# A change to a kernel

A Trainium2 kernel in raw Bass. Each change is traced through the code before it is run; then its result is given, and at the end why.

## The inputs

The reference program's inputs, by name, type and shape:

~~~text
dense_ctx: float32 [2048, 16]
ids: int32 [2048, 40]
tbl_0: float32 [1000, 32]
tbl_1: float32 [1250, 32]
tbl_2: float32 [1000, 32]
tbl_3: float32 [12500, 32]
tbl_4: float32 [1000, 32]
tbl_5: float32 [125000, 32]
tbl_6: float32 [12500, 32]
tbl_7: float32 [1000, 32]
tbl_8: float32 [1000, 32]
tbl_9: float32 [12500, 32]
tbl_10: float32 [12500, 32]
tbl_11: float32 [1000, 32]
tbl_12: float32 [125000, 32]
tbl_13: float32 [1000, 32]
tbl_14: float32 [125000, 32]
tbl_15: float32 [1250, 32]
tbl_16: float32 [125000, 32]
tbl_17: float32 [1250, 32]
tbl_18: float32 [1000, 32]
tbl_19: float32 [1250, 32]
tbl_20: float32 [1000, 32]
tbl_21: float32 [125000, 32]
tbl_22: float32 [125000, 32]
tbl_23: float32 [1000, 32]
tbl_24: float32 [12500, 32]
tbl_25: float32 [125000, 32]
tbl_26: float32 [1000, 32]
tbl_27: float32 [12500, 32]
tbl_28: float32 [1250, 32]
tbl_29: float32 [12500, 32]
tbl_30: float32 [1250, 32]
tbl_31: float32 [1000, 32]
tbl_32: float32 [1000, 32]
tbl_33: float32 [1000, 32]
tbl_34: float32 [1000, 32]
tbl_35: float32 [1250, 32]
tbl_36: float32 [1000, 32]
tbl_37: float32 [1250, 32]
tbl_38: float32 [1000, 32]
tbl_39: float32 [1250, 32]
W_top1: float32 [796, 512]
b_top1: float32 [512]
W_top2: float32 [512, 256]
b_top2: float32 [256]
W_top3: float32 [256, 1]
L0_rec_W: float32 [780, 32, 32]
~~~

## The kernel

This version passes the check below.

~~~python
from contextlib import ExitStack
import numpy as np
import concourse.bass as bass
from concourse import mybir
F32 = mybir.dt.float32
F32R = mybir.dt.float32r
I32 = mybir.dt.int32
ACT = mybir.ActivationFunctionType
ALU = mybir.AluOpType
PART = 128
BATCH, FIELDS, EMB, DENSE = 2048, 40, 32, 16
HID1, HID2 = 512, 256
CHUNK = 512
CHUNKS = BATCH // CHUNK
Q = PART // EMB
GROUPS = FIELDS // Q
GATHERS = CHUNK // EMB
SLOTS = 5
PAIRS = FIELDS * (FIELDS - 1) // 2
WCOLS = PAIRS * EMB
BLOCK = WCOLS // Q
PIECE = 480
PIECES = BLOCK // PIECE
LOADS = [(0, 2), (2, 5), (5, 8), (8, PIECES)]
QUADS = GROUPS * (GROUPS + 1) // 2
PER_KT = PART // (Q * Q)
KT = -(-QUADS // PER_KT)
DENSE_ROW = Q * (PER_KT - 1)
M1, M2 = HID1 // PART, HID2 // PART
TRANSPOSE, SPLIT, STACK, MLP, REDUCE = "transpose", "split", "stack", "mlp", "reduce"
STEPS = [(TRANSPOSE, 0, Q + 2), (SPLIT, 0, Q + 1)] + [(STACK, f, Q - f) for f in range(Q)]
CONSTS = 4 + 5 * Q
LAYERS = [(KT, M1), (M1, M2), (M2, 1)]
MLP_OUTS = M1 + M2 + 1
MLP_STEPS = [(layer_, m_, k_) for layer_, (ins_, outs_) in enumerate(LAYERS)
             for m_ in range(outs_) for k_ in range(ins_)]
MLP_PACE = [6, 5, 3, 4, 3, 3, 2, 2, 2, 2, 2, 2, 2]
def mlp_out(layer, m):
    return sum(outs for _, outs in LAYERS[:layer]) + m
def wait(engine, semaphore, count):
    if not (isinstance(count, int) and count <= 0):
        engine.wait_ge(semaphore, count)
def weight_col(i, j):
    return (i * (i - 1) // 2 + j) * EMB
def quads_of(g):
    for c in range(g + 1):
        yield g * (g + 1) // 2 + c, c
def steps_of(g, n, c, last):
    if last and g == GROUPS - 1:
        return []
    return [(what, f) for what, f, ahead in STEPS if c == max(g + 1 - ahead, 0)]
def tensor_steps(g, n, c, last, with_mlp):
    stacks = [(what, f) for what, f in steps_of(g, n, c, last) if what == STACK]
    mlp = []
    if with_mlp and n < len(MLP_PACE):
        done = sum(MLP_PACE[:n])
        mlp = [(MLP, step) for step in MLP_STEPS[done:done + MLP_PACE[n]]]
    for at, step in enumerate(stacks):
        yield step
        yield from mlp[at:at + 1]
    if n:
        yield REDUCE, n - 1
    yield from mlp[len(stacks):]
def tiles_of(g, c):
    for r in reversed(range(Q)):
        v = Q if c < g else r
        if v:
            yield r, v
def tile_span(kt, r):
    there = []
    for g in range(GROUPS):
        for n, c in quads_of(g):
            if n // PER_KT == kt and r in [x for x, _ in tiles_of(g, c)]:
                there.append(n)
    return there[0], there[-1]
def build(nc, ids, bases, table, dense, wt, w1, b1, w2, b2, w3, out):
    ctx = ExitStack()
    with ctx:
        def sb(name, shape, dt=F32):
            return ctx.enter_context(nc.sbuf_tensor(name, shape, dt))
        def sem(name):
            return ctx.enter_context(nc.semaphore(name))
        weights = sb("weights", [PART, WCOLS + EMB], F32R)
        rows = sb("rows", [PART, SLOTS, CHUNK])
        eT = sb("eT", [PART, GROUPS, CHUNK])
        hi = sb("hi", [PART, CHUNK], F32R)
        lo = sb("lo", [PART, CHUNK], F32R)
        stacks = sb("stacks", [PART, 2 * Q, CHUNK], F32R)
        prods = sb("prods", [PART, 2, Q, CHUNK])
        zs = sb("zs", [PART, KT, CHUNK])
        h1s = sb("h1s", [PART, M1 - 1, CHUNK])
        w1s = sb("w1s", [PART, KT, HID1])
        w2s = sb("w2s", [PART, M1, HID2])
        w3s = sb("w3s", [PART, M2])
        b1s = sb("b1s", [PART, M1])
        b2s = sb("b2s", [PART, M2])
        idx_all = sb("idx_all", [PART, GROUPS, CHUNKS, GATHERS], I32)
        idx = sb("idx", [PART, GROUPS, GATHERS], I32)
        base = sb("base", [PART, GROUPS], I32)
        place = sb("place", [PART, Q, PART + EMB], F32R)
        select = sb("select", [PART, EMB + DENSE_ROW])
        ident = zs[:, 0, 0:PART]
        raw = [prods[:, j // Q, j % Q, 0:PIECE] for j in range(2 * Q)]
        raw += [zs[:, 1 + j, 0:PIECE] for j in range(PIECES - 2 * Q)]
        w_place = stacks[:, 0:2, :].rearrange("p a n -> p (a n)")[:, 0:Q * (PART + 2 * EMB)]
        w_place = w_place.rearrange("p (q n) -> p q n", q=Q)
        w_hi = [stacks[:, 2 + 2 * j, 0:PIECE] for j in range(3)]
        w_lo = [stacks[:, 3 + 2 * j, 0:PIECE] for j in range(3)]
        h1_parts = [h1s[:, m, :] for m in range(M1 - 1)] + [zs[:, 3, :]]
        h2_parts = [zs[:, 4 + m, :] for m in range(M2)]
        y_row = zs[0:1, KT - 1, :]
        tps = ctx.enter_context(nc.psum_tensor("tps", [PART, Q, CHUNK], F32))
        zps = ctx.enter_context(nc.psum_tensor("zps", [PART, CHUNK], F32))
        stack_ps = ctx.enter_context(nc.psum_tensor("stack_ps", [PART, 2, CHUNK], F32))
        mlp_ps = ctx.enter_context(nc.psum_tensor("mlp_ps", [PART, CHUNK], F32))
        w_banks = [[tps[:, r, 0:PIECE] for r in range(Q)],
                   [zps[:, 0:PIECE], stack_ps[:, 0, 0:PIECE], stack_ps[:, 1, 0:PIECE], mlp_ps[:, 0:PIECE]]]
        between_banks = [mlp_ps[:, :]] * MLP_OUTS
        last_banks = [tps[:, m, :] for m in range(M1)] + [stack_ps[:, m, :] for m in range(M2)] + [zps[:, :]]
        ids_loaded = sem("ids_loaded")
        ids_based = sem("ids_based")
        idx_copied = [sem(f"idx_copied{g}") for g in range(GROUPS)]
        rows_gathered = [sem(f"rows_gathered{s}") for s in range(SLOTS)]
        slot_open = sem("slot_open")
        w_loaded = [sem(f"w_loaded{s}") for s in range(len(LOADS))]
        w_hi_split = sem("w_hi_split")
        w_lo_split = sem("w_lo_split")
        w_stacked = sem("w_stacked")
        w_act_drained = sem("w_act_drained")
        w_dve_drained = sem("w_dve_drained")
        ident_built = sem("ident_built")
        consts_built = sem("consts_built")
        mlp_loaded = sem("mlp_loaded")
        dense_loaded = sem("dense_loaded")
        transposed = sem("transposed")
        hi_split = sem("hi_split")
        lo_split = sem("lo_split")
        stack_filled = sem("stack_filled")
        stack_drained = sem("stack_drained")
        mlp_filled = sem("mlp_filled")
        mlp_drained = sem("mlp_drained")
        t_filled = sem("t_filled")
        multiplied = sem("multiplied")
        reduced = sem("reduced")
        z_drained = sem("z_drained")
        y_stored = sem("y_stored")
        block = ctx.enter_context(nc.Block())
        @block.sync
        def _(sp):
            sp.dma_start(idx_all[:], ids).then_inc(ids_loaded, 16)
            sp.dma_start(base[:], bases).then_inc(ids_loaded, 16)
            for (a, b), loaded in zip(LOADS, w_loaded):
                if b <= 2 * Q:
                    dst = prods[:, :, :, 0:PIECE].rearrange("p a r n -> p (a r) n")[:, a:b, :]
                else:
                    dst = zs[:, 1 + a - 2 * Q:1 + b - 2 * Q, 0:PIECE]
                sp.dma_start(dst, wt[:, a:b, :]).then_inc(loaded, 16)
            sp.wait_ge(ids_based, GROUPS)
            with sp.Fori(1, CHUNKS) as t:
                for g in range(GROUPS):
                    sp.wait_ge(rows_gathered[g % SLOTS], (t * (GROUPS // SLOTS) + (g // SLOTS - 1)) * (16 * GATHERS))
                    sp.dma_start(idx[:, g, :], idx_all[:, g, bass.ds(t, 1), :]).then_inc(idx_copied[g], 16)
        @block.gpsimd
        def _(pool):
            pool.memset(ident, 0.0).then_inc(ident_built, 1)
            pool.wait_ge(ident_built, 1)
            pool.affine_select(out=ident, in_=ident, compare_op=ALU.not_equal, fill=1.0, base=0,
                               pattern=[[-1, PART]], channel_multiplier=1).then_inc(ident_built, 1)
            def gather(g, row_ids):
                for m in range(GATHERS):
                    pool.indirect_dma_start(
                        rows[:, g % SLOTS, m * EMB:(m + 1) * EMB], None, table,
                        bass.IndirectOffsetOnAxis(ap=row_ids[:, m:m + 1], axis=0),
                    ).then_inc(rows_gathered[g % SLOTS], 16)
            for g in range(GROUPS):
                pool.wait_ge(ids_based, g + 1)
                if g >= SLOTS:
                    pool.wait_ge(transposed, g - SLOTS + 1)
                gather(g, idx_all[:, g, 0, :])
            with pool.Fori(1, CHUNKS) as t:
                for g in range(GROUPS):
                    pool.wait_ge(idx_copied[g], t * 16)
                    pool.wait_ge(transposed, t * GROUPS + (g - SLOTS + 1))
                    pool.sem_inc(slot_open, 1)
                    gather(g, idx[:, g, :])
        @block.scalar
        def _(act):
            for dst, src in ((w1s, w1), (w2s, w2), (w3s, w3), (b1s, b1), (b2s, b2)):
                act.dma_start(dst[:], src).then_inc(mlp_loaded, 16)
            def split_raw(j):
                load = [a <= j < b for a, b in LOADS].index(True)
                act.wait_ge(w_loaded[load], 16)
                wait(act, w_stacked, Q * (j - 2))
                act.activation(w_hi[j % 3], raw[j], ACT.Copy).then_inc(w_hi_split, 1)
            split_raw(0)
            split_raw(1)
            for j in range(PIECES):
                for r in range(Q // 2):
                    act.wait_ge(w_stacked, Q * j + r + 1)
                    at = r * BLOCK + j * PIECE
                    act.activation(weights[:, at:at + PIECE], w_banks[j % 2][r], ACT.Copy).then_inc(w_act_drained, 1)
                if j + 2 < PIECES:
                    split_raw(j + 2)
            def split_hi(t, g):
                act.wait_ge(transposed, t * GROUPS + (g + 1))
                wait(act, stack_filled, (t * GROUPS + g) * Q)
                act.activation(hi[:, :], eT[:, g % GROUPS, :], ACT.Copy).then_inc(hi_split, 1)
            def drain_stack(t, g, f):
                act.wait_ge(stack_filled, (t * GROUPS + g) * Q + (f + 1))
                act.activation(stacks[:, g % 2 * Q + f, :], stack_ps[:, f % 2, :], ACT.Copy).then_inc(stack_drained, 1)
            def drain_z(t, kt):
                act.wait_ge(reduced, t * QUADS + min((kt + 1) * PER_KT, QUADS))
                if kt < KT - 1:
                    act.activation(zs[:, kt, :], zps[:, :], ACT.Copy).then_inc(z_drained, 1)
                else:
                    wait(act, y_stored, t * 16)
                    for r in range(Q):
                        part = slice(EMB * r, EMB * r + DENSE_ROW)
                        last = act.activation(zs[part, kt, :], zps[part, :], ACT.Copy)
                    last.then_inc(z_drained, 1)
            def drain_mlp(t, banks, layer, m):
                out_tile = mlp_out(layer, m)
                act.wait_ge(mlp_filled, t * MLP_OUTS + (out_tile + 1))
                if layer < 2:
                    dst, bias = [(h1_parts, b1s), (h2_parts, b2s)][layer]
                    act.activation(dst[m], banks[out_tile], ACT.Relu, bias=bias[:, m:m + 1]).then_inc(mlp_drained, 1)
                else:
                    act.activation(y_row, banks[out_tile][0:1, :], ACT.Copy).then_inc(mlp_drained, 1)
                    act.wait_ge(mlp_drained, t * MLP_OUTS + MLP_OUTS)
                    act.dma_start(out[0:1, bass.ts(t, CHUNK)], y_row).then_inc(y_stored, 16)
            def chunk(t, first=False, last=False):
                for g in range(GROUPS):
                    for n, c in quads_of(g):
                        if (SPLIT, 0) in steps_of(g, n, c, last):
                            split_hi(t, g + 1)
                        for what, which in tensor_steps(g, n, c, last, not first):
                            if what == STACK:
                                drain_stack(t, g + 1, which)
                            if what == MLP and which[2] == LAYERS[which[0]][0] - 1:
                                drain_mlp(t - 1, between_banks, which[0], which[1])
                            if what == REDUCE and (which + 1) % PER_KT == 0:
                                drain_z(t, which // PER_KT)
                        if n == PER_KT:
                            for r in range(Q):
                                act.dma_start(zs[EMB * r + DENSE_ROW:EMB * (r + 1), KT - 1, :],
                                              dense[r * Q:(r + 1) * Q, bass.ts(t, CHUNK)]).then_inc(dense_loaded, 16)
                drain_z(t, KT - 1)
            act.wait_ge(mlp_loaded, 16 * 5)
            split_hi(0, 0)
            for f in range(Q):
                drain_stack(0, 0, f)
            chunk(0, first=True)
            with act.Fori(1, CHUNKS - 1) as t:
                chunk(t)
            chunk(CHUNKS - 1, last=True)
            for layer, (_, outs) in enumerate(LAYERS):
                for m in range(outs):
                    drain_mlp(CHUNKS - 1, last_banks, layer, m)
            act.wait_ge(y_stored, 16 * CHUNKS)
        @block.vector
        def _(dve):
            dve.wait_ge(ids_loaded, 32)
            for g in range(GROUPS):
                group = idx_all[:, g].rearrange("p t m -> p (t m)")
                dve.tensor_tensor(group, group, base[:, g:g + 1].to_broadcast([PART, CHUNKS * GATHERS]),
                                  ALU.add).then_inc(ids_based, 1)
            dve.memset(place[:, :, :].bitcast(F32), 0.0).then_inc(consts_built, 1)
            dve.memset(select[:, :], 0.0).then_inc(consts_built, 1)
            dve.memset(weights[:, WCOLS:].bitcast(F32), 0.0).then_inc(consts_built, 1)
            dve.memset(w_place.bitcast(F32), 0.0).then_inc(consts_built, 1)
            dve.wait_ge(consts_built, 4)
            dve.wait_ge(ident_built, 2)
            for r in range(Q):
                part = slice(EMB * r, EMB * (r + 1))
                dve.memset(select[part, DENSE_ROW + r:DENSE_ROW + r + 1], 1.0).then_inc(consts_built, 1)
                for to in (EMB, 3 * EMB):
                    dve.tensor_copy(place[part, r, to:to + EMB], ident[part, part]).then_inc(consts_built, 1)
                for to in (2 * EMB, 3 * EMB):
                    dve.tensor_copy(w_place[part, r, to:to + EMB], ident[part, part]).then_inc(consts_built, 1)
            def split_raw(j):
                dve.wait_ge(w_hi_split, j + 1)
                dve.tensor_tensor(w_lo[j % 3], raw[j], w_hi[j % 3].bitcast(F32), ALU.subtract).then_inc(w_lo_split, 1)
            split_raw(0)
            for j in range(PIECES):
                if j + 1 < PIECES:
                    split_raw(j + 1)
                for r in range(Q // 2, Q):
                    dve.wait_ge(w_stacked, Q * j + r + 1)
                    at = r * BLOCK + j * PIECE
                    dve.tensor_copy(weights[:, at:at + PIECE], w_banks[j % 2][r]).then_inc(w_dve_drained, 1)
            def transpose(t, g):
                slot = g % SLOTS
                dve.wait_ge(rows_gathered[slot], (t * (GROUPS // SLOTS) + (g // SLOTS + 1)) * (16 * GATHERS))
                dve.transpose(eT[:, g % GROUPS, :], rows[:, slot, :]).then_inc(transposed, 1)
            def split_lo(t, g):
                dve.wait_ge(hi_split, t * GROUPS + (g + 1))
                dve.tensor_tensor(lo[:, :], eT[:, g % GROUPS, :], hi[:, :].bitcast(F32),
                                  ALU.subtract).then_inc(lo_split, 1)
            def chunk(t, last=False):
                for g in range(GROUPS):
                    for n, c in quads_of(g):
                        for what, _ in steps_of(g, n, c, last):
                            if what == TRANSPOSE:
                                wait(dve, multiplied, t * (2 * QUADS) + 2 * n)
                                transpose(t, g + 1)
                            if what == SPLIT:
                                split_lo(t, g + 1)
                        if c == 0:
                            dve.wait_ge(transposed, t * GROUPS + (g + 1))
                        wait(dve, reduced, t * QUADS + max(n - 1, 0))
                        for pair in range(2):
                            dve.wait_ge(t_filled, t * (2 * QUADS) + (2 * n + pair + 1))
                            r0, nr, width = 2 * pair, 2, PART
                            if c == g:
                                r0, nr, width = (1, 1, EMB) if pair == 0 else (2, 2, 3 * EMB)
                            dve.tensor_tensor(prods[0:width, n % 2, r0:r0 + nr, :], tps[0:width, r0:r0 + nr, :],
                                              eT[0:width, c:c + 1, :].to_broadcast([width, nr, CHUNK]),
                                              ALU.mult).then_inc(multiplied, 1)
            dve.wait_ge(w_lo_split, PIECES)
            transpose(0, 0)
            split_lo(0, 0)
            chunk(0)
            with dve.Fori(1, CHUNKS - 1) as t:
                chunk(t)
            chunk(CHUNKS - 1, last=True)
        @block.tensor
        def _(pe):
            pe.wait_ge(consts_built, CONSTS)
            for j in range(PIECES):
                pe.wait_ge(w_lo_split, j + 1)
                wait(pe, w_act_drained, Q // 2 * (j - 1))
                wait(pe, w_dve_drained, Q // 2 * (j - 1))
                for r in range(Q):
                    pe.matmul(w_banks[j % 2][r], w_place[:, r, 2 * EMB:2 * EMB + PART], w_hi[j % 3],
                              start=True, stop=False)
                    pe.matmul(w_banks[j % 2][r], w_place[:, r, 0:PART], w_lo[j % 3],
                              start=False, stop=True).then_inc(w_stacked, 1)
            pe.wait_ge(w_act_drained, Q // 2 * PIECES)
            pe.wait_ge(w_dve_drained, Q // 2 * PIECES)
            def stack(t, g, f):
                if f == 0:
                    pe.wait_ge(lo_split, t * GROUPS + (g + 1))
                wait(pe, stack_drained, (t * GROUPS + g) * Q + (f - 1))
                pe.matmul(stack_ps[:, f % 2, :], place[:, f, EMB:EMB + PART], hi[:, :], start=True, stop=False)
                pe.matmul(stack_ps[:, f % 2, :], place[:, f, 0:PART], lo[:, :],
                          start=False, stop=True).then_inc(stack_filled, 1)
            def transform(t, g, n, c):
                if c == 0:
                    pe.wait_ge(stack_drained, (t * GROUPS + g) * Q + Q)
                there = [r for r, _ in tiles_of(g, c)]
                for pair in range(2):
                    wait(pe, multiplied, t * (2 * QUADS) + (2 * n - 1 + pair))
                    for r in (2 * pair, 2 * pair + 1):
                        if r in there:
                            at = weight_col(g * Q + r, c * Q)
                            last = pe.matmul(tps[:, r, :], weights[:, at:at + PART],
                                             stacks[:, (g % 2) * Q + r, :], start=True, stop=True)
                    last.then_inc(t_filled, 1)
            def reduce(t, n):
                g, c = [(g, c) for g in range(GROUPS) for at, c in quads_of(g) if at == n][0]
                kt, slot = n // PER_KT, n % PER_KT
                if slot == 0:
                    wait(pe, z_drained, t * KT + kt)
                pe.wait_ge(multiplied, t * (2 * QUADS) + (2 * n + 2))
                for r, v in tiles_of(g, c):
                    first, final = tile_span(kt, r)
                    at = DENSE_ROW - Q * slot
                    last = pe.matmul(zps[EMB * r:EMB * (r + 1), :],
                                     select[0:EMB * v, at:at + EMB], prods[0:EMB * v, n % 2, r, :],
                                     start=n == first, stop=n == final)
                last.then_inc(reduced, 1)
            def mlp(t, banks, layer, m, k):
                out_tile = mlp_out(layer, m)
                if layer == 0 and m == 0 and k == 0:
                    pe.wait_ge(dense_loaded, t * (16 * Q) + 16 * Q)
                    pe.wait_ge(z_drained, t * KT + KT)
                elif layer == 0 and k == 0 or layer == 1 and m > 0 and k == 0:
                    pe.wait_ge(mlp_drained, t * MLP_OUTS + out_tile)
                elif layer == 1 and m == 0:
                    pe.wait_ge(mlp_drained, t * MLP_OUTS + (k + 1 if k else M1))
                elif layer == 2 and k == 0:
                    pe.wait_ge(mlp_drained, t * MLP_OUTS + out_tile)
                w = [w1s, w2s][layer][:, k, m * PART:(m + 1) * PART] if layer < 2 else w3s[:, k:k + 1]
                x = [zs[:, k, :], h1_parts[k % M1], h2_parts[k % M2]][layer]
                dst = banks[out_tile] if layer < 2 else banks[out_tile][0:1, :]
                end = k == LAYERS[layer][0] - 1
                last = pe.matmul(dst, w, x, start=k == 0, stop=end)
                if end:
                    last.then_inc(mlp_filled, 1)
            def chunk(t, first=False, last=False):
                for g in range(GROUPS):
                    for n, c in quads_of(g):
                        transform(t, g, n, c)
                        for what, which in tensor_steps(g, n, c, last, not first):
                            if what == STACK:
                                stack(t, g + 1, which)
                            if what == REDUCE:
                                reduce(t, which)
                            if what == MLP:
                                mlp(t - 1, between_banks, *which)
                reduce(t, QUADS - 1)
            for f in range(Q):
                stack(0, 0, f)
            chunk(0, first=True)
            pe.wait_ge(mlp_loaded, 16 * 5)
            with pe.Fori(1, CHUNKS - 1) as t:
                chunk(t)
            chunk(CHUNKS - 1, last=True)
            for layer, (ins, outs) in enumerate(LAYERS):
                for m in range(outs):
                    for k in range(ins):
                        mlp(CHUNKS - 1, last_banks, layer, m, k)
def kernel(**inputs):
    import concourse.bacc as bacc
    from concourse.bass_utils import run_bass_kernel_spmd
    x = {name: np.asarray(a) for name, a in inputs.items()}
    ids = x["ids"].reshape(CHUNKS, GATHERS, EMB, GROUPS, Q).transpose(4, 2, 3, 0, 1)
    ids = ids.reshape(PART, GROUPS, CHUNKS, GATHERS)
    tables = [x[f"tbl_{f}"] for f in range(FIELDS)]
    first = np.cumsum([0] + [len(a) for a in tables[:-1]], dtype=np.int32)
    bases = np.repeat(first.reshape(GROUPS, Q).T, EMB, axis=0)
    number = {}
    for a in range(FIELDS):
        for b in range(a + 1, FIELDS):
            number[a, b] = len(number)
    order = [number[j, i] for i in range(FIELDS) for j in range(i)]
    wt = x["L0_rec_W"][order].transpose(2, 0, 1).reshape(EMB, Q, BLOCK)
    wt = wt.transpose(1, 0, 2).reshape(PART, PIECES, PIECE)
    w1 = np.zeros((KT, PART, HID1), x["W_top1"].dtype)
    for g in range(GROUPS):
        for n, c in quads_of(g):
            for r, v in tiles_of(g, c):
                for q in range(v):
                    row = number[c * Q + q, g * Q + r]
                    w1[n // PER_KT, EMB * r + Q * (n % PER_KT) + q] = x["W_top1"][row]
    for d in range(DENSE):
        w1[KT - 1, EMB * (d // Q) + DENSE_ROW + d % Q] = x["W_top1"][PAIRS + d]
    arrays = {
        "ids": ids,
        "bases": bases,
        "table": np.concatenate(tables),
        "dense": x["dense_ctx"].T,
        "wt": wt,
        "w1": w1.transpose(1, 0, 2),
        "b1": x["b_top1"].reshape(M1, PART).T,
        "w2": x["W_top2"].reshape(M1, PART, HID2).transpose(1, 0, 2),
        "b2": x["b_top2"].reshape(M2, PART).T,
        "w3": x["W_top3"].reshape(M2, PART).T,
    }
    arrays = {f"in_{name}": np.ascontiguousarray(a) for name, a in arrays.items()}
    nc = bacc.Bacc("TRN2", target_bir_lowering=False, num_devices=1)
    aps = {name: nc.dram_tensor(name, a.shape, mybir.dt.from_np(a.dtype), kind="ExternalInput").ap()
           for name, a in arrays.items()}
    out = nc.dram_tensor("out_y", (BATCH, 1), F32, kind="ExternalOutput").ap()
    build(nc, aps["in_ids"], aps["in_bases"], aps["in_table"], aps["in_dense"], aps["in_wt"],
          aps["in_w1"], aps["in_b1"], aps["in_w2"], aps["in_b2"], aps["in_w3"], out.rearrange("b o -> o b"))
    r = run_bass_kernel_spmd(nc, [arrays], core_ids=[0])
    return r.results[0]["out_y"]
~~~

## The check

Each version is built for the chip and then run in the instruction-level simulator with its race detector on. The run must end, and the outputs must be finite and agree with the reference within bounds. A version can fail by a data race, a semaphore race, a deadlock, NaN or inf, wrong values, a read of memory that it has not written, or a refusal by the build. The simulator fills memory that was never written with NaN and refuses most reads of bytes that still belong to an earlier tile.

## Change 1, to the kernel above

~~~diff
--- before.py
+++ after.py
@@ -10,31 +10,35 @@
 PART = 128
 BATCH, FIELDS, EMB, DENSE = 2048, 40, 32, 16
 HID1, HID2 = 512, 256
-CHUNK = 512
+CHUNK = 256
 CHUNKS = BATCH // CHUNK
 Q = PART // EMB
 GROUPS = FIELDS // Q
 GATHERS = CHUNK // EMB
-SLOTS = 5
 PAIRS = FIELDS * (FIELDS - 1) // 2
 WCOLS = PAIRS * EMB
 BLOCK = WCOLS // Q
 PIECE = 480
 PIECES = BLOCK // PIECE
 LOADS = [(0, 2), (2, 5), (5, 8), (8, PIECES)]
+RAW_PRODS = 8
+W_BUFS = 3
+BANK = 512
 QUADS = GROUPS * (GROUPS + 1) // 2
 PER_KT = PART // (Q * Q)
 KT = -(-QUADS // PER_KT)
 DENSE_ROW = Q * (PER_KT - 1)
 M1, M2 = HID1 // PART, HID2 // PART
 TRANSPOSE, SPLIT, STACK, MLP, REDUCE = "transpose", "split", "stack", "mlp", "reduce"
-STEPS = [(TRANSPOSE, 0, Q + 2), (SPLIT, 0, Q + 1)] + [(STACK, f, Q - f) for f in range(Q)]
+STEPS = [(TRANSPOSE, 0, 6), (SPLIT, 0, 5)] + [(STACK, p, 4 - p) for p in range(Q // 2)]
+COPY_Z_AT = PER_KT * (KT - 1) + 1
+PROD_SLOTS = 4
 CONSTS = 4 + 5 * Q
 LAYERS = [(KT, M1), (M1, M2), (M2, 1)]
 MLP_OUTS = M1 + M2 + 1
 MLP_STEPS = [(layer_, m_, k_) for layer_, (ins_, outs_) in enumerate(LAYERS)
              for m_ in range(outs_) for k_ in range(ins_)]
-MLP_PACE = [6, 5, 3, 4, 3, 3, 2, 2, 2, 2, 2, 2, 2]
+MLP_PACE = [0, 2, 2, 2, 2, 2] + [1] * 28
 def mlp_out(layer, m):
     return sum(outs for _, outs in LAYERS[:layer]) + m
 def wait(engine, semaphore, count):
@@ -66,6 +70,10 @@
         v = Q if c < g else r
         if v:
             yield r, v
+def reuse(n, slots):
+    if n >= slots:
+        return n - slots + 1
+    return max(last for last in range(QUADS) if last % slots == n % slots) + 1 - QUADS
 def tile_span(kt, r):
     there = []
     for g in range(GROUPS):
@@ -81,14 +89,18 @@
         def sem(name):
             return ctx.enter_context(nc.semaphore(name))
         weights = sb("weights", [PART, WCOLS + EMB], F32R)
-        rows = sb("rows", [PART, SLOTS, CHUNK])
+        rows = sb("rows", [PART, GROUPS, CHUNK])
         eT = sb("eT", [PART, GROUPS, CHUNK])
-        hi = sb("hi", [PART, CHUNK], F32R)
-        lo = sb("lo", [PART, CHUNK], F32R)
-        stacks = sb("stacks", [PART, 2 * Q, CHUNK], F32R)
-        prods = sb("prods", [PART, 2, Q, CHUNK])
-        zs = sb("zs", [PART, KT, CHUNK])
-        h1s = sb("h1s", [PART, M1 - 1, CHUNK])
+        hi = sb("hi", [PART, 2, CHUNK], F32R)
+        lo = sb("lo", [PART, 2, CHUNK], F32R)
+        stacks = sb("stacks", [PART, 2, Q, CHUNK], F32R)
+        prods = sb("prods", [PART, PROD_SLOTS, Q, CHUNK])
+        z_all = sb("z_all", [PART, 2 * KT - 1, CHUNK])
+        z_new = z_all[:, 0:KT - 1, :]
+        zs = z_all[:, KT - 1:, :]
+        h1s = sb("h1s", [PART, M1, CHUNK])
+        h2s = sb("h2s", [PART, M2, CHUNK])
+        y_row = sb("y_row", [1, CHUNK])
         w1s = sb("w1s", [PART, KT, HID1])
         w2s = sb("w2s", [PART, M1, HID2])
         w3s = sb("w3s", [PART, M2])
@@ -99,28 +111,31 @@
         base = sb("base", [PART, GROUPS], I32)
         place = sb("place", [PART, Q, PART + EMB], F32R)
         select = sb("select", [PART, EMB + DENSE_ROW])
-        ident = zs[:, 0, 0:PART]
-        raw = [prods[:, j // Q, j % Q, 0:PIECE] for j in range(2 * Q)]
-        raw += [zs[:, 1 + j, 0:PIECE] for j in range(PIECES - 2 * Q)]
-        w_place = stacks[:, 0:2, :].rearrange("p a n -> p (a n)")[:, 0:Q * (PART + 2 * EMB)]
+        w_parts = sb("w_parts", [PART, 2 * W_BUFS, PIECE], F32R)
+        w_hi = [w_parts[:, 2 * j, :] for j in range(W_BUFS)]
+        w_lo = [w_parts[:, 2 * j + 1, :] for j in range(W_BUFS)]
+        prods_flat = prods[:, :, :, :].rearrange("p a r n -> p (a r n)")
+        z_flat = z_all[:, :, :].rearrange("p k n -> p (k n)")
+        ident = z_flat[:, (2 * KT - 1) * CHUNK - PART:]
+        raw = [prods_flat[:, j * PIECE:(j + 1) * PIECE] for j in range(RAW_PRODS)]
+        raw += [z_flat[:, j * PIECE:(j + 1) * PIECE] for j in range(PIECES - RAW_PRODS)]
+        w_place = stacks[:, 0, :, :].rearrange("p a n -> p (a n)")[:, 0:Q * (PART + 2 * EMB)]
         w_place = w_place.rearrange("p (q n) -> p q n", q=Q)
-        w_hi = [stacks[:, 2 + 2 * j, 0:PIECE] for j in range(3)]
-        w_lo = [stacks[:, 3 + 2 * j, 0:PIECE] for j in range(3)]
-        h1_parts = [h1s[:, m, :] for m in range(M1 - 1)] + [zs[:, 3, :]]
-        h2_parts = [zs[:, 4 + m, :] for m in range(M2)]
-        y_row = zs[0:1, KT - 1, :]
-        tps = ctx.enter_context(nc.psum_tensor("tps", [PART, Q, CHUNK], F32))
-        zps = ctx.enter_context(nc.psum_tensor("zps", [PART, CHUNK], F32))
-        stack_ps = ctx.enter_context(nc.psum_tensor("stack_ps", [PART, 2, CHUNK], F32))
-        mlp_ps = ctx.enter_context(nc.psum_tensor("mlp_ps", [PART, CHUNK], F32))
-        w_banks = [[tps[:, r, 0:PIECE] for r in range(Q)],
-                   [zps[:, 0:PIECE], stack_ps[:, 0, 0:PIECE], stack_ps[:, 1, 0:PIECE], mlp_ps[:, 0:PIECE]]]
-        between_banks = [mlp_ps[:, :]] * MLP_OUTS
-        last_banks = [tps[:, m, :] for m in range(M1)] + [stack_ps[:, m, :] for m in range(M2)] + [zps[:, :]]
+        tps = ctx.enter_context(nc.psum_tensor("tps", [PART, 2, Q, CHUNK], F32))
+        zps = ctx.enter_context(nc.psum_tensor("zps", [PART, 2, BANK], F32))
+        stack_ps = ctx.enter_context(nc.psum_tensor("stack_ps", [PART, Q // 2, CHUNK], F32))
+        mlp_ps = ctx.enter_context(nc.psum_tensor("mlp_ps", [PART, BANK], F32))
+        t_banks = tps[:, :, :, :].rearrange("p a r n -> p (a r n)")
+        t_banks = [t_banks[:, at:at + BANK] for at in range(0, 2 * Q * CHUNK, BANK)]
+        stack_bank = stack_ps[:, :, :].rearrange("p a n -> p (a n)")
+        w_banks = [[bank[:, 0:PIECE] for bank in t_banks],
+                   [bank[:, 0:PIECE] for bank in (zps[:, 0], zps[:, 1], stack_bank, mlp_ps)]]
+        between_banks = [mlp_ps[:, 0:CHUNK]] * MLP_OUTS
+        last_banks = [bank[:, 0:CHUNK] for bank in t_banks + [stack_bank, mlp_ps, zps[:, KT % 2]]]
         ids_loaded = sem("ids_loaded")
         ids_based = sem("ids_based")
         idx_copied = [sem(f"idx_copied{g}") for g in range(GROUPS)]
-        rows_gathered = [sem(f"rows_gathered{s}") for s in range(SLOTS)]
+        rows_gathered = [sem(f"rows_gathered{g}") for g in range(GROUPS)]
         slot_open = sem("slot_open")
         w_loaded = [sem(f"w_loaded{s}") for s in range(len(LOADS))]
         w_hi_split = sem("w_hi_split")
@@ -143,6 +158,7 @@
         multiplied = sem("multiplied")
         reduced = sem("reduced")
         z_drained = sem("z_drained")
+        z_copied = sem("z_copied")
         y_stored = sem("y_stored")
         block = ctx.enter_context(nc.Block())
         @block.sync
@@ -150,15 +166,13 @@
             sp.dma_start(idx_all[:], ids).then_inc(ids_loaded, 16)
             sp.dma_start(base[:], bases).then_inc(ids_loaded, 16)
             for (a, b), loaded in zip(LOADS, w_loaded):
-                if b <= 2 * Q:
-                    dst = prods[:, :, :, 0:PIECE].rearrange("p a r n -> p (a r) n")[:, a:b, :]
-                else:
-                    dst = zs[:, 1 + a - 2 * Q:1 + b - 2 * Q, 0:PIECE]
+                flat, first = (prods_flat, 0) if b <= RAW_PRODS else (z_flat, RAW_PRODS)
+                dst = flat[:, (a - first) * PIECE:(b - first) * PIECE].rearrange("p (j n) -> p j n", n=PIECE)
                 sp.dma_start(dst, wt[:, a:b, :]).then_inc(loaded, 16)
             sp.wait_ge(ids_based, GROUPS)
             with sp.Fori(1, CHUNKS) as t:
                 for g in range(GROUPS):
-                    sp.wait_ge(rows_gathered[g % SLOTS], (t * (GROUPS // SLOTS) + (g // SLOTS - 1)) * (16 * GATHERS))
+                    sp.wait_ge(rows_gathered[g], t * (16 * GATHERS))
                     sp.dma_start(idx[:, g, :], idx_all[:, g, bass.ds(t, 1), :]).then_inc(idx_copied[g], 16)
         @block.gpsimd
         def _(pool):
@@ -169,18 +183,16 @@
             def gather(g, row_ids):
                 for m in range(GATHERS):
                     pool.indirect_dma_start(
-                        rows[:, g % SLOTS, m * EMB:(m + 1) * EMB], None, table,
+                        rows[:, g, m * EMB:(m + 1) * EMB], None, table,
                         bass.IndirectOffsetOnAxis(ap=row_ids[:, m:m + 1], axis=0),
-                    ).then_inc(rows_gathered[g % SLOTS], 16)
+                    ).then_inc(rows_gathered[g], 16)
             for g in range(GROUPS):
                 pool.wait_ge(ids_based, g + 1)
-                if g >= SLOTS:
-                    pool.wait_ge(transposed, g - SLOTS + 1)
                 gather(g, idx_all[:, g, 0, :])
             with pool.Fori(1, CHUNKS) as t:
                 for g in range(GROUPS):
                     pool.wait_ge(idx_copied[g], t * 16)
-                    pool.wait_ge(transposed, t * GROUPS + (g - SLOTS + 1))
+                    pool.wait_ge(transposed, t * GROUPS + (g + 1 - GROUPS))
                     pool.sem_inc(slot_open, 1)
                     gather(g, idx[:, g, :])
         @block.scalar
@@ -190,8 +202,8 @@
             def split_raw(j):
                 load = [a <= j < b for a, b in LOADS].index(True)
                 act.wait_ge(w_loaded[load], 16)
-                wait(act, w_stacked, Q * (j - 2))
-                act.activation(w_hi[j % 3], raw[j], ACT.Copy).then_inc(w_hi_split, 1)
+                wait(act, w_stacked, Q * (j - W_BUFS + 1))
+                act.activation(w_hi[j % W_BUFS], raw[j], ACT.Copy).then_inc(w_hi_split, 1)
             split_raw(0)
             split_raw(1)
             for j in range(PIECES):
@@ -203,31 +215,36 @@
                     split_raw(j + 2)
             def split_hi(t, g):
                 act.wait_ge(transposed, t * GROUPS + (g + 1))
-                wait(act, stack_filled, (t * GROUPS + g) * Q)
-                act.activation(hi[:, :], eT[:, g % GROUPS, :], ACT.Copy).then_inc(hi_split, 1)
-            def drain_stack(t, g, f):
-                act.wait_ge(stack_filled, (t * GROUPS + g) * Q + (f + 1))
-                act.activation(stacks[:, g % 2 * Q + f, :], stack_ps[:, f % 2, :], ACT.Copy).then_inc(stack_drained, 1)
+                wait(act, stack_filled, (t * GROUPS + g - 1) * (Q // 2))
+                act.activation(hi[:, g % 2, :], eT[:, g % GROUPS, :], ACT.Copy).then_inc(hi_split, 1)
+            def drain_stack(t, g, p):
+                act.wait_ge(stack_filled, (t * GROUPS + g) * (Q // 2) + (p + 1))
+                act.activation(stacks[:, g % 2, 2 * p:2 * p + 2, :], stack_ps[:, :, :], ACT.Copy).then_inc(stack_drained, 1)
             def drain_z(t, kt):
                 act.wait_ge(reduced, t * QUADS + min((kt + 1) * PER_KT, QUADS))
-                if kt < KT - 1:
-                    act.activation(zs[:, kt, :], zps[:, :], ACT.Copy).then_inc(z_drained, 1)
-                else:
-                    wait(act, y_stored, t * 16)
-                    for r in range(Q):
-                        part = slice(EMB * r, EMB * r + DENSE_ROW)
-                        last = act.activation(zs[part, kt, :], zps[part, :], ACT.Copy)
-                    last.then_inc(z_drained, 1)
+                wait(act, z_copied, t)
+                dst = z_new[:, kt, :] if kt < KT - 1 else zs[:, kt, :]
+                act.activation(dst, zps[:, kt % 2, 0:CHUNK], ACT.Copy).then_inc(z_drained, 1)
+            def copy_z(t):
+                act.wait_ge(z_drained, t * KT + (KT - 1))
+                act.activation(zs[:, 0:KT - 1, :], z_new, ACT.Copy).then_inc(z_copied, 1)
+            def finish_z(t):
+                drain_z(t, KT - 1)
+                act.wait_ge(z_drained, t * KT + KT)
+                for r in range(Q):
+                    act.dma_start(zs[EMB * r + DENSE_ROW:EMB * (r + 1), KT - 1, :],
+                                  dense[r * Q:(r + 1) * Q, bass.ts(t, CHUNK)]).then_inc(dense_loaded, 16)
             def drain_mlp(t, banks, layer, m):
                 out_tile = mlp_out(layer, m)
                 act.wait_ge(mlp_filled, t * MLP_OUTS + (out_tile + 1))
                 if layer < 2:
-                    dst, bias = [(h1_parts, b1s), (h2_parts, b2s)][layer]
-                    act.activation(dst[m], banks[out_tile], ACT.Relu, bias=bias[:, m:m + 1]).then_inc(mlp_drained, 1)
+                    dst, bias = [(h1s, b1s), (h2s, b2s)][layer]
+                    act.activation(dst[:, m, :], banks[out_tile], ACT.Relu, bias=bias[:, m:m + 1]).then_inc(mlp_drained, 1)
                 else:
-                    act.activation(y_row, banks[out_tile][0:1, :], ACT.Copy).then_inc(mlp_drained, 1)
+                    wait(act, y_stored, t * 16)
+                    act.activation(y_row[:, :], banks[out_tile][0:1, :], ACT.Copy).then_inc(mlp_drained, 1)
                     act.wait_ge(mlp_drained, t * MLP_OUTS + MLP_OUTS)
-                    act.dma_start(out[0:1, bass.ts(t, CHUNK)], y_row).then_inc(y_stored, 16)
+                    act.dma_start(out[0:1, bass.ts(t, CHUNK)], y_row[:, :]).then_inc(y_stored, 16)
             def chunk(t, first=False, last=False):
                 for g in range(GROUPS):
                     for n, c in quads_of(g):
@@ -240,15 +257,13 @@
                                 drain_mlp(t - 1, between_banks, which[0], which[1])
                             if what == REDUCE and (which + 1) % PER_KT == 0:
                                 drain_z(t, which // PER_KT)
-                        if n == PER_KT:
-                            for r in range(Q):
-                                act.dma_start(zs[EMB * r + DENSE_ROW:EMB * (r + 1), KT - 1, :],
-                                              dense[r * Q:(r + 1) * Q, bass.ts(t, CHUNK)]).then_inc(dense_loaded, 16)
-                drain_z(t, KT - 1)
+                        if n == COPY_Z_AT and not last:
+                            copy_z(t)
+                finish_z(t)
             act.wait_ge(mlp_loaded, 16 * 5)
             split_hi(0, 0)
-            for f in range(Q):
-                drain_stack(0, 0, f)
+            for p in range(Q // 2):
+                drain_stack(0, 0, p)
             chunk(0, first=True)
             with act.Fori(1, CHUNKS - 1) as t:
                 chunk(t)
@@ -279,7 +294,7 @@
                     dve.tensor_copy(w_place[part, r, to:to + EMB], ident[part, part]).then_inc(consts_built, 1)
             def split_raw(j):
                 dve.wait_ge(w_hi_split, j + 1)
-                dve.tensor_tensor(w_lo[j % 3], raw[j], w_hi[j % 3].bitcast(F32), ALU.subtract).then_inc(w_lo_split, 1)
+                dve.tensor_tensor(w_lo[j % W_BUFS], raw[j], w_hi[j % W_BUFS].bitcast(F32), ALU.subtract).then_inc(w_lo_split, 1)
             split_raw(0)
             for j in range(PIECES):
                 if j + 1 < PIECES:
@@ -289,33 +304,29 @@
                     at = r * BLOCK + j * PIECE
                     dve.tensor_copy(weights[:, at:at + PIECE], w_banks[j % 2][r]).then_inc(w_dve_drained, 1)
             def transpose(t, g):
-                slot = g % SLOTS
-                dve.wait_ge(rows_gathered[slot], (t * (GROUPS // SLOTS) + (g // SLOTS + 1)) * (16 * GATHERS))
-                dve.transpose(eT[:, g % GROUPS, :], rows[:, slot, :]).then_inc(transposed, 1)
+                dve.wait_ge(rows_gathered[g % GROUPS], (t + g // GROUPS + 1) * (16 * GATHERS))
+                wait(dve, multiplied, (t + g // GROUPS - 1) * QUADS + (QUADS - GROUPS + g % GROUPS + 1))
+                dve.transpose(eT[:, g % GROUPS, :], rows[:, g % GROUPS, :]).then_inc(transposed, 1)
             def split_lo(t, g):
                 dve.wait_ge(hi_split, t * GROUPS + (g + 1))
-                dve.tensor_tensor(lo[:, :], eT[:, g % GROUPS, :], hi[:, :].bitcast(F32),
+                dve.tensor_tensor(lo[:, g % 2, :], eT[:, g % GROUPS, :], hi[:, g % 2, :].bitcast(F32),
                                   ALU.subtract).then_inc(lo_split, 1)
             def chunk(t, last=False):
                 for g in range(GROUPS):
                     for n, c in quads_of(g):
                         for what, _ in steps_of(g, n, c, last):
                             if what == TRANSPOSE:
-                                wait(dve, multiplied, t * (2 * QUADS) + 2 * n)
                                 transpose(t, g + 1)
                             if what == SPLIT:
                                 split_lo(t, g + 1)
                         if c == 0:
                             dve.wait_ge(transposed, t * GROUPS + (g + 1))
-                        wait(dve, reduced, t * QUADS + max(n - 1, 0))
-                        for pair in range(2):
-                            dve.wait_ge(t_filled, t * (2 * QUADS) + (2 * n + pair + 1))
-                            r0, nr, width = 2 * pair, 2, PART
-                            if c == g:
-                                r0, nr, width = (1, 1, EMB) if pair == 0 else (2, 2, 3 * EMB)
-                            dve.tensor_tensor(prods[0:width, n % 2, r0:r0 + nr, :], tps[0:width, r0:r0 + nr, :],
-                                              eT[0:width, c:c + 1, :].to_broadcast([width, nr, CHUNK]),
-                                              ALU.mult).then_inc(multiplied, 1)
+                        wait(dve, reduced, t * QUADS + reuse(n, PROD_SLOTS))
+                        dve.wait_ge(t_filled, t * QUADS + (n + 1))
+                        r0, width = (1, (Q - 1) * EMB) if c == g else (0, PART)
+                        dve.tensor_tensor(prods[0:width, n % PROD_SLOTS, r0:, :], tps[0:width, n % 2, r0:, :],
+                                          eT[0:width, c:c + 1, :].to_broadcast([width, Q - r0, CHUNK]),
+                                          ALU.mult).then_inc(multiplied, 1)
             dve.wait_ge(w_lo_split, PIECES)
             transpose(0, 0)
             split_lo(0, 0)
@@ -331,49 +342,51 @@
                 wait(pe, w_act_drained, Q // 2 * (j - 1))
                 wait(pe, w_dve_drained, Q // 2 * (j - 1))
                 for r in range(Q):
-                    pe.matmul(w_banks[j % 2][r], w_place[:, r, 2 * EMB:2 * EMB + PART], w_hi[j % 3],
+                    pe.matmul(w_banks[j % 2][r], w_place[:, r, 2 * EMB:2 * EMB + PART], w_hi[j % W_BUFS],
                               start=True, stop=False)
-                    pe.matmul(w_banks[j % 2][r], w_place[:, r, 0:PART], w_lo[j % 3],
+                    pe.matmul(w_banks[j % 2][r], w_place[:, r, 0:PART], w_lo[j % W_BUFS],
                               start=False, stop=True).then_inc(w_stacked, 1)
             pe.wait_ge(w_act_drained, Q // 2 * PIECES)
             pe.wait_ge(w_dve_drained, Q // 2 * PIECES)
-            def stack(t, g, f):
-                if f == 0:
+            def stack(t, g, p):
+                if p == 0:
                     pe.wait_ge(lo_split, t * GROUPS + (g + 1))
-                wait(pe, stack_drained, (t * GROUPS + g) * Q + (f - 1))
-                pe.matmul(stack_ps[:, f % 2, :], place[:, f, EMB:EMB + PART], hi[:, :], start=True, stop=False)
-                pe.matmul(stack_ps[:, f % 2, :], place[:, f, 0:PART], lo[:, :],
-                          start=False, stop=True).then_inc(stack_filled, 1)
+                wait(pe, stack_drained, (t * GROUPS + g) * (Q // 2) + p)
+                for at in range(2):
+                    f = 2 * p + at
+                    pe.matmul(stack_ps[:, at, :], place[:, f, EMB:EMB + PART], hi[:, g % 2, :], start=True, stop=False)
+                    last = pe.matmul(stack_ps[:, at, :], place[:, f, 0:PART], lo[:, g % 2, :], start=False, stop=True)
+                last.then_inc(stack_filled, 1)
             def transform(t, g, n, c):
                 if c == 0:
-                    pe.wait_ge(stack_drained, (t * GROUPS + g) * Q + Q)
-                there = [r for r, _ in tiles_of(g, c)]
-                for pair in range(2):
-                    wait(pe, multiplied, t * (2 * QUADS) + (2 * n - 1 + pair))
-                    for r in (2 * pair, 2 * pair + 1):
-                        if r in there:
-                            at = weight_col(g * Q + r, c * Q)
-                            last = pe.matmul(tps[:, r, :], weights[:, at:at + PART],
-                                             stacks[:, (g % 2) * Q + r, :], start=True, stop=True)
-                    last.then_inc(t_filled, 1)
+                    pe.wait_ge(stack_drained, (t * GROUPS + g) * (Q // 2) + Q // 2)
+                wait(pe, multiplied, t * QUADS + reuse(n, 2))
+                for r, _ in tiles_of(g, c):
+                    at = weight_col(g * Q + r, c * Q)
+                    last = pe.matmul(tps[:, n % 2, r, :], weights[:, at:at + PART],
+                                     stacks[:, g % 2, r, :], start=True, stop=True)
+                last.then_inc(t_filled, 1)
             def reduce(t, n):
                 g, c = [(g, c) for g in range(GROUPS) for at, c in quads_of(g) if at == n][0]
                 kt, slot = n // PER_KT, n % PER_KT
                 if slot == 0:
-                    wait(pe, z_drained, t * KT + kt)
-                pe.wait_ge(multiplied, t * (2 * QUADS) + (2 * n + 2))
+                    wait(pe, z_drained, t * KT + (kt - 1 if kt else 0))
+                pe.wait_ge(multiplied, t * QUADS + (n + 1))
                 for r, v in tiles_of(g, c):
                     first, final = tile_span(kt, r)
                     at = DENSE_ROW - Q * slot
-                    last = pe.matmul(zps[EMB * r:EMB * (r + 1), :],
-                                     select[0:EMB * v, at:at + EMB], prods[0:EMB * v, n % 2, r, :],
+                    last = pe.matmul(zps[EMB * r:EMB * (r + 1), kt % 2, 0:CHUNK],
+                                     select[0:EMB * v, at:at + EMB], prods[0:EMB * v, n % PROD_SLOTS, r, :],
                                      start=n == first, stop=n == final)
                 last.then_inc(reduced, 1)
             def mlp(t, banks, layer, m, k):
                 out_tile = mlp_out(layer, m)
                 if layer == 0 and m == 0 and k == 0:
+                    if banks is between_banks:
+                        pe.wait_ge(z_copied, t + 1)
+                    wait(pe, mlp_drained, t * MLP_OUTS)
+                elif layer == 0 and m == 0 and k == KT - 1:
                     pe.wait_ge(dense_loaded, t * (16 * Q) + 16 * Q)
-                    pe.wait_ge(z_drained, t * KT + KT)
                 elif layer == 0 and k == 0 or layer == 1 and m > 0 and k == 0:
                     pe.wait_ge(mlp_drained, t * MLP_OUTS + out_tile)
                 elif layer == 1 and m == 0:
@@ -381,7 +394,8 @@
                 elif layer == 2 and k == 0:
                     pe.wait_ge(mlp_drained, t * MLP_OUTS + out_tile)
                 w = [w1s, w2s][layer][:, k, m * PART:(m + 1) * PART] if layer < 2 else w3s[:, k:k + 1]
-                x = [zs[:, k, :], h1_parts[k % M1], h2_parts[k % M2]][layer]
+                z = z_new if banks is last_banks and k < KT - 1 else zs
+                x = [z[:, k, :], h1s[:, k % M1, :], h2s[:, k % M2, :]][layer]
                 dst = banks[out_tile] if layer < 2 else banks[out_tile][0:1, :]
                 end = k == LAYERS[layer][0] - 1
                 last = pe.matmul(dst, w, x, start=k == 0, stop=end)
@@ -399,8 +413,8 @@
                             if what == MLP:
                                 mlp(t - 1, between_banks, *which)
                 reduce(t, QUADS - 1)
-            for f in range(Q):
-                stack(0, 0, f)
+            for p in range(Q // 2):
+                stack(0, 0, p)
             chunk(0, first=True)
             pe.wait_ge(mlp_loaded, 16 * 5)
             with pe.Fori(1, CHUNKS - 1) as t:
~~~

### Trace

1. Hunks in order.
 - Constants: CHUNK 256, so CHUNKS 8, GATHERS 8; SLOTS goes; STEPS works per pair p; PROD_SLOTS 4; COPY_Z_AT = 8*6+1 = 49; MLP_PACE is longer.
 - `reuse` is added.
 - SBUF: `rows` gets 10 slots, hi/lo/stacks two, `z_all` holds `z_new` (6) and `zs` (7); h1s, h2s, y_row and w_parts are separate.
 - PSUM: tps is two slots, zps two banks, stack_ps and mlp_ps one bank each.
 - Semaphores: rows_gathered per group, new z_copied.
 - sync and gpsimd: raw loads and gather waits.
 - scalar: drain_stack per pair, drain_z, copy_z, finish_z.
 - vector: one multiply per quad.
 - tensor: stack, transform, reduce, mlp waits and operands.

2. Space. Bytes per partition: weights 99968, rows and eT 20480, hi and lo 4096, stacks 8192, prods 16384, z_all 13312, h1s/h2s/y_row 7168, w1s/w2s 18432, small MLP tensors 32, indices and base 2920, place and select 2800, w_parts 11520. The total is 205304 against about 212992, and the old layout summed to 212536. PSUM: 4+2+1+1 = 8 banks. It fits.

3. Raw overlays. prods_flat has 4096 columns and 8*480 = 3840 are used. z_flat has 3328; five pieces use 2400 and ident starts at 3200, so there is no overlap. w_place needs 768 of 1024 columns of stacks slot 0. stacks slot 0 is first rewritten after `stack_filled`, which comes after all weight matmuls. Closed.

4. Gathers. `pool.wait_ge(transposed, t * GROUPS + (g + 1 - GROUPS))`: t=1, g=0 gives 1, group 0 of chunk 0. `rows_gathered[g]` reaches 128 per chunk; sync waits t*128 before overwriting idx, and DVE waits (t+g//10+1)*128. transpose(t,10) falls at g=9, c=4, n=49, and waits multiplied t*55+46, the last reader of eT[0] (n=45). Closed.

5. hi/lo and stacks. split_hi for group g waits (10t+g-1)*2 stack fills, so group g-2, the same slot, is consumed. `wait(pe, stack_drained, (t * GROUPS + g) * (Q // 2) + p)` holds PE until the only stack bank is empty. Two accumulation groups share that bank, but the first ends before the second starts; the Trainium skill (PSUM page) says a later `first_mm` clears bits, not data. Closed.

6. tps and prods. reuse(n,2): n=0 gives 54+1-55 = 0, n=1 gives -1, n=2 gives 1; each names the multiply of quad n-2 or the previous chunk's last user. reuse(n,4): n=0 gives -2 (quad 52), n=2 gives 0 (quad 54), n=4 gives 1. PE writes banks of slot n%2 while DVE reads the other slot's banks. The diagonal case reads rows 0..95, tiles 1..3, all written. The last weight column is 24864+128 = 24992, the tensor's width. Closed.

7. zps. reduce for kt waits `t * KT + (kt - 1 if kt else 0)`: kt=1 gives 7t (bank 1 last used by kt=5 of t-1, count 7t-1); kt=6 gives 7t+5, so kt=0..4 are drained and bank 0 is free. Correct for the bank. It does not cover kt=5, whose drain makes the count 7t+6.

8. z flow in a middle chunk. drain_z(t,kt<6) writes z_new after z_copied >= t. copy_z(t) at n=49 waits z_drained 7t+6 and writes zs. PE's last layer-0 read of zs for t-1 lies before n=34 (pace sums 10+28 = 38 steps), and drain_z(t,5) waited reduced 55t+48, so the copy is ordered behind it. mlp(t) in chunk t+1 waits z_copied t+1. The kt=6 tile and dense rows: finish_z waits z_drained 7t+7, then issues four DMAs; PE at k=6 waits 64(t+1). Closed.

9. Deadlock. At n=1 PE may reach mlp k=0, needing z_copied, issued at n=49 of the chunk before. k=6 is step 6 at n=4, after finish_z. ACT follows `tensor_steps` in PE's order, so each mlp_drained wait meets a drain that precedes ACT's later waits. DVE's split_lo at n needs ACT's split_hi at n, which needs PE only through n-1 work. No cycle appears.

10. The last chunk, t=7. ACT calls `if n == COPY_Z_AT and not last`, so no copy; PE reads `z_new if banks is last_banks and k < KT - 1`. Who orders z_new[:,5] before that read? Writer: at n=48 ACT meets REDUCE 47, (47+1)%8 = 0, and runs drain_z(7,5), whose `.then_inc(z_drained, 1)` takes z_drained to 55 (7*7+6). Reader: after reduce(7,54), PE runs mlp(7, last_banks, 0, 0, k), k=0..6.

11. PE's waits before k=5. At k=0 the branch `if banks is between_banks` skips z_copied; `wait(pe, mlp_drained, t * MLP_OUTS)` asks 49, met by chunk 6's y drain near n=33, before ACT writes z_new[:,5]. k=1..5 meet no branch. The dense wait sits under `k == KT - 1`, that is k=6, one matmul after k=5. The last z_drained wait on PE is reduce(48): 7*7+5 = 54, covering kt=0..4 only.

12. Indirect order? After n=48 with last and g=9, `steps_of` returns [], so there is no stack_drained, hi_split or lo_split wait. The MLP steps ended at n=33. PE's remaining waits are on `multiplied` (DVE), and DVE waits only on `reduced`, `t_filled` and, at c=0, `transposed`; none follows from ACT's drain. So no chain runs from the ACT write of z_new[:,5] to the PE read at k=5. On time the drain probably lands early, since PE still waits for six or more DVE multiplies, so values would probably be right; but nothing orders the pair. The Trainium skill (the Big Picture page) states that engines run in parallel and synchronize only through semaphores. This is a real missing order, and z_new[:,5] also held chunk 6's values.

13. Remaining places. last_banks: t_banks follow multiplied 55 of the last chunk; stack_bank was drained; mlp_ps was drained at mlp_drained 49. zps[:,1] for y comes after mlp_drained waits, hence after ACT's kt=5 drain. y_row waits y_stored t*16. New shapes are legal: the ACT copy of 6x256 elements is SBUF to SBUF, and DVE has one PSUM input.

14. Forecast. One fault stands: z_new[:,5] in the last chunk, written by ACT and read by PE at k=5 with the only covering wait placed at k=6. It is unordered on every schedule, so the race detector should report it; no earlier failure was found.

Verdict before the run: it fails with a data race (chance of passing: 6 in 100).

### Result

The version failed with a data race.

~~~text
RaceCondition: Single-core race (core 0)
READ(z_all) without proper synchronization with prior op WRITE(z_all) which is Activation instruction #430, but this READ is only synchronized with Activation instructions through #429.
Prior Instruction I-1263 : ACT Activation wait:S[z_copied]>=7 out=[dt.float32@z_all_set+1280:[[3328, 128], [1, 256]]] in=[dt.float32@zps_set+512:[[1024, 128], [1, 256]], 0, 1, 0] func=ActivationFunctionType.Copy  update:S[z_drained]++1
Current Instruction I-4704 :  PE Matmult out=[dt.float32@tps_set:[[2048, 128], [1, 256]]] in=[dt.float32@z_all_set+1280:[[3328, 128], [1, 256]], dt.float32@w1s_set+2560:[[3584, 128], [1, 128]]] start_tensor_calc=False stop_tensor_calc=False tile_size=(128, 128) tile_position=(0, 0) 
~~~

## Trying a fix

Steps 10 to 12 found this fault: the READ is the k=5 matmul of `z_new` for `last_banks`, and the unsynchronized WRITE is Activation #430, `drain_z(7, 5)`. PE needs `z_drained` at 7*7+6 = 55 before it; the branch that waits `z_copied` otherwise is the place.

~~~diff
--- before.py
+++ after.py
@@ -385,4 +385,6 @@
                     if banks is between_banks:
                         pe.wait_ge(z_copied, t + 1)
+                    else:
+                        pe.wait_ge(z_drained, t * KT + (KT - 1))
                     wait(pe, mlp_drained, t * MLP_OUTS)
                 elif layer == 0 and m == 0 and k == KT - 1:
~~~

The count 55 includes the drain of kt=5, so all six `z_new` tiles precede the reads. That drain needs only `reduced` 433 and `z_copied` 7, both supplied earlier, so no deadlock follows. The drain of kt=6 raises the count to 56, but it follows the counted drains on ACT, so the wait stays exact. Tile 6 remains behind `dense_loaded`. The main risk is a fault hidden in the final MLP or the output store. Chance of passing: 90 in 100.

The patched version passed the check.

The pass confirms that the `else` wait for `z_drained` 55 orders the write of `z_new[:, 5]` before its read, without a deadlock; the patched version was not run on a chip. The patch cures the fault. Placed at k=0, it also holds k=0 to 4 behind the drain of kt=5, although the earlier wait for 54 covers their tiles. The same wait under `k == KT - 2` would order the k=5 read without that extra hold, but it was not run.

## Why change 1 failed

The deciding rule is from the Trainium skill's Big Picture page: engines run in parallel and are ordered only by semaphores. The passing kernel had `pe.wait_ge(z_drained, t * KT + KT)` before k=0, which covered every z tile in every chunk. A chip lacks the missing order too and could read chunk 6's `z_new[:, 5]`; on usual timing the drain likely lands first (not run).

The trace in hindsight. The forecast of a data race was right. Steps 10 to 12 decided it and hold: the writer's count, the reader at k=5, the last covering wait, and no indirect chain through DVE. Recounted and agreeing: 205304 bytes, the `reuse` values 0, -1, 1 and -2, 0, 1, the 38 MLP steps ending at n=33, and 64(t+1) for `dense_loaded`. The patched version, which adds only this wait, settles in the simulator the doubts on deadlock (step 9) and the overlays (step 3). Step 12's words on timing, "On time the drain probably lands early", remain a guess, not run. Step 14 named no second fault, and the run showed none.

To carry over. When a last trip reads a buffer directly that other trips copy first, check on its branch that the first read of each slice is ordered after that slice's producer, by a wait or by a chain of waits. A wait placed after the read, or one that covers only earlier slices, does not order that read.
